# A change to a kernel

A Trainium2 kernel in raw Bass. Each change is traced through the code before it is run; then its result is given, and at the end why.

## The inputs

From the reference program:

~~~python
kernel_name = 'mk_rec_standalone_d1_rec_r8_3a41ec'
~~~

The reference program's inputs, by name, type and shape:

~~~text
r_x: float32 [512, 32, 128]
r_noise: float32 [512, 32, 8]
L0_rec_ln1_w: float32 [128]
L0_rec_ln1_b: float32 [128]
L0_rec_ln2_w: float32 [128]
L0_rec_ln2_b: float32 [128]
L0_rec_Wq: float32 [4, 128, 32]
L0_rec_Wk: float32 [4, 128, 32]
L0_rec_Wv: float32 [4, 128, 32]
L0_rec_Wo: float32 [128, 128]
L0_rec_bo: float32 [128]
L0_rec_Wr: float32 [128, 8]
L0_rec_br: float32 [8]
L0_rec_Wn: float32 [128, 8]
L0_rec_bn: float32 [8]
L0_rec_Wsk: float32 [128, 1]
L0_rec_bsk: float32 [1]
L0_rec_W1: float32 [8, 128, 512]
L0_rec_b1: float32 [8, 512]
L0_rec_W2: float32 [8, 512, 128]
L0_rec_b2: float32 [8, 128]
~~~

## The kernel

This version passes the check below. Parts that the changes do not touch are left out, as marked.

~~~python
from contextlib import ExitStack
import concourse.bass as bass
from concourse import mybir
ALU = mybir.AluOpType
ACT = mybir.ActivationFunctionType
AX = mybir.AxisListType
F32 = mybir.dt.float32
F32R = mybir.dt.float32r
BF16 = mybir.dt.bfloat16
U32 = mybir.dt.uint32
P = 128
EPS = 1e-5
NEG = -1e30
def wait(eng, sem, value):
    if not (isinstance(value, int) and value <= 0):
        eng.wait_ge(sem, value)
def build(nc, x, noise, ln1_w, ln1_b, ln2_w, ln2_b, Wq, Wk, Wv, Wo, bo, Wr, br, Wn, bn, Wsk, bsk,
          W1, b1, W2, b2, out):
    B, T, C = x.shape
    H, _, HS = Wq.shape
    E, _, HF = W1.shape
    K = 2
    N = B * T
    J = 4
    G = J * P
    NG = N // G
    NB = P // T
    CH = HF // P
    MG = K * N // G + E
    ER = N + G
    RW = 132
    LW = 96
    NL = 2 * E + 1
    FAR = 1 << 24
    BLANKS = 5
    SCALE = float(C) ** -0.5
    assert C == P and HS == 32 and T == 32 and H * HS == C and NG % 4 == 0 and MG % 4 == 0
    xt = x.rearrange("b t c -> (b t) c").rearrange("(n p) c -> p n c", p=P)
    noise_t = noise.rearrange("b t e -> (b t) e").rearrange("(n p) e -> p n e", p=P)
    out_t = out.rearrange("b t c -> (b t) c").rearrange("(n p) c -> p n c", p=P)
    rows = nc.dram_tensor("expert_rows", [E * ER + BLANKS * G, RW], F32, kind="Internal").ap()
    results = nc.dram_tensor("expert_results", [K * N, C], F32, kind="Internal").ap()
    results_t = results.rearrange("(k n p) c -> p k n c", k=K, p=P)
    wsplit1 = nc.dram_tensor("split_weights1", [E * P, 2 * HF + CH], F32, kind="Internal").ap()
    wsplit2 = nc.dram_tensor("split_weights2", [E * P, 2 * HF + 1], F32, kind="Internal").ap()
    ctx = ExitStack()
    with ctx:
        def sb(name, shape, dt=F32):
            return ctx.enter_context(nc.sbuf_tensor(name, shape, dt))
        def sem(name):
            return ctx.enter_context(nc.semaphore(name))
        ident = sb("ident", [P, P])
        before = sb("before", [P, P], BF16)
        ones = sb("ones", [P, P], BF16)
        zeros = sb("zeros", [P, P])
        filler = sb("filler", [P, 2 * P], BF16)
        causal = sb("causal", [P, T])
        in_batch = sb("in_batch", [P, NB, T])
# ... lines 59 to 68 left out
        one = sb("one", [P, 1])
        xres = sb("xres", [P, N // P, C])
        noise_sb = sb("noise_sb", [P, N // P, E])
        gates = sb("gates", [P, N // P, K])
        keep = sb("keep", [P, N // P])
        gdiff = sb("gdiff", [P, N // P])
        gexp = sb("gexp", [P, N // P])
        gden = sb("gden", [P, N // P])
        gfirst = sb("gfirst", [P, N // P])
        gsecond = sb("gsecond", [P, N // P])
        fill = sb("fill", [P, E])
        stats = sb("stats", [P, 2, J, 6])
        moments = sb("moments", [P, 2, J, 2])
# ... lines 82 to 88 left out
        z1 = sb("z1", [P, 2, J, C])
        z2 = sb("z2", [P, 2, J, C])
# ... lines 91 to 111 left out
        top = sb("top", [P, J, 8])
# ... lines 113 to 121 left out
        token = sb("token", [P, K, J])
        pay = sb("pay", [P, 2, K, J, RW])
# ... lines 124 to 128 left out
        ends = sb("ends", [P, E])
# ... lines 130 to 144 left out
        blank = sb("blank", [P, J, RW])
# ... lines 146 to 155 left out
        hhi = sb("hhi", [P, CH, G], F32R)
        hlo = sb("hlo", [P, CH, G], F32R)
        yT = sb("yT", [C, G])
        yin = [hhi[:, 0:K], hhi[:, K:2 * K], hlo[:, 0:K], hlo[:, K:2 * K]]
        yin = [y.rearrange("p k (j c) -> p k j c", c=C).bitcast(F32) for y in yin]
        half = z1
        fin = z2
        xg = [pay[:, i // 2, i % 2] for i in range(4)]
        yrow = [(z1, z2)[i // 2][:, i % 2] for i in range(4)]
        ps = ctx.enter_context(nc.psum_tensor("ps", [P, 8, 512], F32))
# ... lines 166 to 182 left out
        s_blank_word = sem("blank_word")
        s_blank_out = sem("blank_out")
        s_pay_zeroed = sem("pay_zeroed")
# ... lines 186 to 210 left out
        s_x1_made = sem("x1_made")
# ... lines 212 to 215 left out
        s_route = sem("route")
# ... lines 217 to 224 left out
        s_table = sem("table")
        s_fill_u = sem("fill_u")
        s_gate_exp = sem("gate_exp")
        s_gate = sem("gate")
        s_pads_out = sem("pads_out")
        s_zeros_set = sem("zeros_set")
        s_results_zeroed = sem("results_zeroed")
        s_e_in0 = sem("e_in0")
        s_e_in1 = sem("e_in1")
        s_e_in2 = sem("e_in2")
# ... lines 235 to 243 left out
        s_words_kept = sem("words_kept")
# ... lines 245 to 255 left out
        s_yrow_copied = sem("yrow_copied")
        s_res_out0 = sem("res_out0")
        s_res_out1 = sem("res_out1")
        s_res_out2 = sem("res_out2")
        s_res_out3 = sem("res_out3")
        s_f_in0 = sem("f_in0")
        s_f_in1 = sem("f_in1")
        s_f_in2 = sem("f_in2")
        s_f_in3 = sem("f_in3")
        s_f_half = sem("f_half")
        s_f_made = sem("f_made")
        s_f_out0 = sem("f_out0")
        s_f_out1 = sem("f_out1")
        x_in, sent = [s_x_in0, s_x_in1], [s_sent0, s_sent1]
        w1_in, w2_in = [s_w1_in0, s_w1_in1, s_w1_in2, s_w1_in3], [s_w2_in0, s_w2_in1, s_w2_in2, s_w2_in3]
        e_in = [s_e_in0, s_e_in1, s_e_in2, s_e_in3]
        res_out = [s_res_out0, s_res_out1, s_res_out2, s_res_out3]
        f_in, f_out = [s_f_in0, s_f_in1, s_f_in2, s_f_in3], [s_f_out0, s_f_out1]
        Y_BANKS = (4, 7)
        NORM = 7
        ROUTE = 18
        SENT = 16 * K * J
        CONSTS = 16 * 11
        TABLE = 16
        pay_u = pay[:].bitcast(U32)
        blank_u = blank[:].bitcast(U32)
        def pair(n, par, per):
            if isinstance(n, int):
                return (n // 2) * per
            return n * (per // 2) - par * (per // 2)
        def quad(n, slot, per):
            if isinstance(n, int):
                return (n // 4) * per
            return n * (per // 4) - slot * (per // 4)
        def blocks(eng, body):
            eng.wait_ge(s_table, TABLE)
            used = eng.value_load(blocks_more[0:1, 0:1], min_val=0, max_val=MG - 4) + 4
            for i in range(4):
                body(i, i)
            with eng.Fori(4, MG - 3, 4) as i:
                with eng.If(i < used):
                    for d in range(4):
                        body(i + d, d)
            return used
        def tiles(a, n):
            return a[:, bass.ds(n * J, J), :]
        def tile(a, n, j):
            return a[:, bass.ds(n * J + j, 1), :]
        def pipeline(eng, step):
            for t in range(-2, 5):
                step(t, t % 2)
            with eng.Fori(5, NG - 4, 2) as t:
                step(t, 1)
                step(t + 1, 0)
            for t in range(NG - 3, NG + 3):
                step(t, t % 2)
        def apart(eng, *waits):
            known = [(q, v if isinstance(v, int) else eng.to_reg(v)) for q, v in waits]
            if not all(isinstance(v, int) for _, v in known):
                eng.wait_ge(s_pool_consts, 1)
            for q, v in known:
                wait(eng, q, v)
        def live(n):
            return not isinstance(n, int) or 0 <= n < NG
        def splits(t):
            at = {**{e - 2: e for e in range(4)}, **{NG - 7 + e: e for e in range(4, E)}}
            return at.get(t) if isinstance(t, int) else None
        def has(i):
            return not isinstance(i, int) or i >= 0
        def upto(n):
            return min(n, NG) if isinstance(n, int) else n
        block = ctx.enter_context(nc.Block())
        @block.sync
        def _(sp):
            def load_x(n, par):
                apart(sp, (s_z1, n - 1))
                sp.dma_start(tiles(xres, n), xt[:, bass.ds(n * J, J), :]).then_inc(x_in[par], 16)
            def zero_results(n):
                sp.dma_start(results[bass.ds(n * K * G, K * G), :].rearrange("(p r) c -> p r c", p=P),
                             zeros[:].unsqueeze(1).to_broadcast([P, K * J, C])).then_inc(s_results_zeroed, 16)
            load_x(0, 0)
            load_x(1, 1)
            sp.dma_start(norm1[:, 0:1], ln1_w.unsqueeze(1)).then_inc(s_consts_in, 16)
            sp.dma_start(norm1[:, 1:2], ln1_b.unsqueeze(1)).then_inc(s_consts_in, 16)
            sp.dma_start(norm2[:, 0:1], ln2_w.unsqueeze(1)).then_inc(s_consts_in, 16)
            sp.dma_start(norm2[:, 1:2], ln2_b.unsqueeze(1)).then_inc(s_consts_in, 16)
            sp.dma_start(wq[:], Wq.rearrange("h c s -> c h s")).then_inc(s_consts_in, 16)
            sp.dma_start(wk[:], Wk.rearrange("h c s -> c h s")).then_inc(s_consts_in, 16)
# ... lines 344 to 351 left out
            sp.dma_start(brouter[:, E:2 * E], bn.partition_broadcast(P)).then_inc(s_biases_in, 16)
            sp.dma_start(brouter[:, 2 * E:NL], bsk.partition_broadcast(P)).then_inc(s_biases_in, 16)
            sp.dma_start(noise_sb[:], noise_t).then_inc(s_noise_in, 16)
            sp.wait_ge(s_zeros_set, 1)
            with sp.Fori(2, NG - 1, 2) as n:
                load_x(n, 0)
                zero_results(n)
                load_x(n + 1, 1)
                zero_results(n + 1)
            zero_results(0)
            zero_results(1)
            with nc.allow_non_contiguous_dma(reason="a few KB of biases"):
                for e in range(E):
                    sp.dma_start(bias_t[:, e, 0:CH], b1[e].rearrange("(k p) -> p k", p=P)).then_inc(s_biases_in, 16)
                    sp.dma_start(bias_t[:, e, CH:CH + 1], b2[e].unsqueeze(1)).then_inc(s_biases_in, 16)
            sp.wait_ge(s_biases_in, 16 * (4 + 2 * E))
            with nc.allow_non_contiguous_dma(reason="a few KB of biases"):
                sp.dma_start(wsplit1.rearrange("(e p) w -> p e w", p=P)[:, :, 2 * HF:],
                             bias_t[:, :, 0:CH]).then_inc(s_bias_out, 16)
                sp.dma_start(wsplit2.rearrange("(e p) w -> p e w", p=P)[:, :, 2 * HF:],
                             bias_t[:, :, CH:CH + 1]).then_inc(s_bias_out, 16)
            sp.wait_ge(s_blank_word, 1)
            for e in range(BLANKS):
                sp.dma_start(rows[E * ER + e * G:E * ER + (e + 1) * G, :].rearrange("(p j) c -> p j c", j=J),
                             blank[:]).then_inc(s_blank_out, 16)
            sp.wait_ge(s_fill_u, 1)
            for e in range(E):
                first = sp.value_load(fill_u[0:1, e:e + 1], min_val=0, max_val=E * ER - G)
                sp.dma_start(rows[bass.ds(first, G), :].rearrange("(p j) c -> p j c", j=J),
                             blank[:]).then_inc(s_pads_out, 16)
            sp.wait_ge(s_blank_out, 16 * BLANKS)
            sp.wait_ge(s_pads_out, 16 * E)
# ... lines 384 to 386 left out
            for q in sent:
                sp.wait_ge(q, SENT * NG // 2)
            def load_block(i, slot):
                row = sp.value_load(rows_at[0:1, bass.ds(i, 1)], min_val=0, max_val=E * ER + (BLANKS - 1) * G)
                at = sp.value_load(weights_at[0:1, bass.ds(i, 1)], min_val=0, max_val=(E - 1) * P)
                apart(sp, (s_x32_made, i - 3),
                          (s_words_kept, i - 3))
                sp.dma_start(xg[slot], rows[bass.ds(row, G), :].rearrange("(p j) c -> p j c", j=J)
                             ).then_inc(e_in[slot], 16)
                apart(sp, (s_yT_made, i - 3))
                sp.dma_start(w1x[:, slot].bitcast(F32), wsplit1[bass.ds(at, P), :]).then_inc(w1_in[slot], 16)
                sp.dma_start(w2x[:, slot].bitcast(F32), wsplit2[bass.ds(at, P), :]).then_inc(w2_in[slot], 16)
            load_block(0, 0)
            used = blocks(sp, lambda i, slot: load_block(i + 1, (slot + 1) % 4))
            apart(sp, *[(q, used * (16 * J // 4)) for q in res_out])
            def load_results(n, slot):
                apart(sp, (s_f_made, n - 3))
                for k in range(K):
                    sp.dma_start(yin[slot][:, k], results_t[:, k, bass.ds(n * J, J), :]).then_inc(f_in[slot], 16)
            for n in range(4):
                load_results(n, n)
            with sp.Fori(4, NG - 3, 4) as n:
                for d in range(4):
                    load_results(n + d, d)
        @block.tensor
        def _(pe):
            def transposes(to, of, ready):
                for j in range(J):
                    m = nc.tensor.transpose(to[:, j * P:(j + 1) * P], of[:, j], ident[:])
                m.then_inc(ready, 1)
            def keep_clock(times):
                for _ in range(times):
                    nc.tensor.matmul(ps[:, 0, 2 * P:4 * P], ones[:], filler[:], start=True, stop=True)
# ... lines 420 to 505 left out
            def rows_in(i, slot):
                pe.wait_ge(e_in[slot], quad(i, slot, 16) + 16)
                wait(pe, s_x32_made, i)
                transposes(ps[:, 5, :], xg[slot][:, :, 0:C], s_xgT_made)
            def rows_out(i):
                wait(pe, s_yT_made, i + 1)
                wait(pe, s_yrow_copied, i)
                transposes(ps[:, 6, :], yT[:].rearrange("c (j p) -> c j p", j=J), s_yrow_made)
            def first_layer(i, slot, c):
                par = slot % 2
                w_hi = w1x[:, slot, c * P:(c + 1) * P]
                w_lo = w1x[:, slot, HF + c * P:HF + (c + 1) * P]
                if c == 0:
                    pe.wait_ge(s_x_lo, i + 1)
                    pe.wait_ge(w1_in[slot], quad(i, slot, 16) + 16)
                wait(pe, s_h_hi, (i - 1) * CH + c + 1)
                nc.tensor.matmul(ps[:, c, :], w_hi, xhi[:, par], start=True, stop=False)
                nc.tensor.matmul(ps[:, c, :], w_hi, xlo[:, par], start=False, stop=False)
                nc.tensor.matmul(ps[:, c, :], w_lo, xhi[:, par], start=False, stop=True).then_inc(s_h_made, 1)
            def second_layer(i, slot, c):
                w_hi = w2x[:, slot, c * P:(c + 1) * P]
                w_lo = w2x[:, slot, HF + c * P:HF + (c + 1) * P]
                if c == 0:
                    pe.wait_ge(w2_in[slot], quad(i, slot, 16) + 16)
                    wait(pe, s_yT_made, i - 1)
                pe.wait_ge(s_h_lo, i * CH + c + 1)
                bank = Y_BANKS[slot % 2]
                nc.tensor.matmul(ps[:, bank, :], w_hi, hhi[:, c], start=(c == 0), stop=False)
                nc.tensor.matmul(ps[:, bank, :], w_lo, hhi[:, c], start=False, stop=False)
                nc.tensor.matmul(ps[:, bank, :], w_hi, hlo[:, c], start=False, stop=(c == CH - 1)).then_inc(s_y_part, 1)
            def experts(i, slot):
                for c in range(CH):
                    if has(i - 1):
                        second_layer(i - 1, (slot - 1) % 4, c)
                    first_layer(i, slot, c)
                    if c == 0 and has(i - 2):
                        rows_out(i - 2)
                    if c == 1:
                        rows_in(i + 1, (slot + 1) % 4)
# ... lines 545 to 555 left out
        def _(act):
            raw = wraw[:].rearrange("p (w f) -> p w f", w=2)
            def load_raw(e):
                act.dma_start(wraw[:, 0:HF], W1[e]).then_inc(s_raw_in, 16)
                act.dma_start(wraw[:, HF:2 * HF].rearrange("p (k c) -> p k c", c=C),
                              W2[e].rearrange("(k p) c -> p k c", p=P)).then_inc(s_raw_in, 16)
            def norm_rows(z, which, n):
                for j in range(J):
                    m = nc.scalar.activation(z[:, j:j + 1], tile(xres, n, j), ACT.Identity,
                                             bias=shift[:, which, j:j + 1], scale=rstd[:, which, j:j + 1])
                return m
            def step(t, par):
# ... lines 568 to 634 left out
                if live(n):
                    wait(act, sent[par], pair(n, par, SENT))
                    nc.scalar.activation(pay[:, par, :, :, 0:C], z2[:, par].unsqueeze(1).to_broadcast([P, K, J, C]),
                                         ACT.Copy).then_inc(s_pay_made, 1)
# ... lines 639 to 645 left out
            act.wait_ge(s_consts_in, CONSTS)
            act.wait_ge(s_pool_consts, 1)
            pipeline(nc.scalar, step)
            act.wait_ge(s_route, NG * ROUTE)
            nc.scalar.activation(gexp[:], gdiff[:], ACT.Exp).then_inc(s_gate_exp, 1)
            def affine_rows(i):
                act.wait_ge(s_xgT_made, i + 1)
                wait(act, s_x_lo, i)
                nc.scalar.activation(x32[:], ps[:, 5, :], ACT.Identity, bias=norm2[:, 1:2],
                                     scale=norm2[:, 0:1]).then_inc(s_x32_made, 1)
            def experts(i, slot):
                for c in range(CH):
                    act.wait_ge(s_h_made, i * CH + c + 1)
                    wait(act, s_h_lo, i * CH + c - 1)
                    b1_c = w1x[:, slot, 2 * HF + c:2 * HF + c + 1].bitcast(F32)
                    nc.scalar.activation(h32[:, c % 2], ps[:, c, :], ACT.Relu, bias=b1_c).then_inc(s_h32_made, 1)
                    wait(act, s_y_part, (i - 1) * CH + c + 1)
                    nc.scalar.activation(hhi[:, c], ps[:, c, :], ACT.Relu, bias=b1_c).then_inc(s_h_hi, 1)
                    if c == 1:
                        affine_rows(i + 1)
            affine_rows(0)
            blocks(nc.scalar, experts)
            def store(n, par):
                act.wait_ge(s_f_made, n + 1)
                act.dma_start(out_t[:, bass.ds(n * J, J), :], fin[:, par]).then_inc(f_out[par], 16)
            with nc.scalar.Fori(0, NG - 1, 2) as n:
                store(n, 0)
                store(n + 1, 1)
            for q in f_out:
                act.wait_ge(q, 16 * NG // 2)
        @block.vector
        def _(dve):
            ev = nc.vector
            def step(t, par):
# ... lines 680 to 684 left out
                if live(n):
                    dve.wait_ge(s_wo_made, n + 1)
                    dve.wait_ge(s_bo_added, n + 1)
                    ev.tensor_tensor(tiles(xres, n), ps[:, 4, :].rearrange("p (j c) -> p j c", j=J), tiles(xres, n),
                                     ALU.add).then_inc(s_x1_made, 1)
                if norms:
                    if live(t + 2):
# ... lines 692 to 745 left out
                if live(n):
                    zn = logit[:, :, E:2 * E]
                    dve.wait_ge(s_noise_log, n + 1)
                    if isinstance(n, int) and n == 0:
                        dve.wait_ge(s_noise_in, 16)
                    ev.scalar_tensor_tensor(spl[:], zn, 0.0, nlog[:], ALU.max, ALU.add).then_inc(s_route, 1)
                    dve.wait_ge(s_route, n * ROUTE + 4)
                    ev.tensor_tensor(nsp[:], spl[:], tiles(noise_sb, n), ALU.mult).then_inc(s_route, 1)
                    dve.wait_ge(s_route, n * ROUTE + 5)
                    ev.tensor_tensor(noisy[:], nsp[:], logit[:, :, 0:E], ALU.add).then_inc(s_route, 1)
                    apart(dve, (s_route, n * ROUTE + 6))
                    for j in range(J):
# ... lines 758 to 760 left out
                    for j in range(J):
                        m = ev.max_index(top_i[:, j], top[:, j], noisy[:, j])
                    m.then_inc(s_route, 1)
                    ev.tensor_tensor(gdiff[:, bass.ds(n * J, J)], top[:, :, 1], top[:, :, 0],
                                     ALU.subtract).then_inc(s_route, 1)
                    dve.wait_ge(s_route, n * ROUTE + 8)
                    ev.scalar_tensor_tensor(top_f[:], top_i[:, :, 0:K].rearrange("p j k -> p k j"), 1.0,
                                            keep[:, bass.ds(n * J, J)].unsqueeze(1).to_broadcast([P, K, J]),
                                            ALU.add, ALU.mult).then_inc(s_route, 1)
                    dve.wait_ge(s_route, n * ROUTE + 10)
                    ev.tensor_tensor(hot[:].rearrange("p k j e -> p (k j) e"),
                                     top_f[:].rearrange("p k j -> p (k j)").unsqueeze(2).to_broadcast([P, K * J, E]),
                                     expert_no[:].unsqueeze(1).to_broadcast([P, K * J, E]),
                                     ALU.is_equal).then_inc(s_route, 1)
                    dve.wait_ge(s_route, n * ROUTE + 11)
                    wait(dve, s_rank_made, n)
                    ev.tensor_tensor(hot_any[:], hot[:, 0], hot[:, 1], ALU.add).then_inc(s_route, 1)
                    ev.tensor_scalar(far[:], keep[:, bass.ds(n * J, J)], -float(FAR), float(FAR), ALU.mult,
                                     ALU.add).then_inc(s_route, 1)
                n = t
                if live(n):
# ... lines 782 to 787 left out
                if live(n):
# ... lines 789 to 800 left out
                    ev.tensor_tensor(rows_of[:, odd].rearrange("p (k j) -> p k j", k=K),
                                     row_sum[:].rearrange("p (k j) -> p k j", k=K),
                                     far[:].unsqueeze(1).to_broadcast([P, K, J]), ALU.add).then_inc(s_route, 1)
                n = t
                if live(n):
# ... lines 806 to 810 left out
                if e is not None:
                    dve.wait_ge(s_cut_high, e + 1)
                    ev.tensor_tensor(wcut[:, :, HF:2 * HF], wraw[:].rearrange("p (w f) -> p w f", w=2),
                                     wcut[:, :, 0:HF].bitcast(F32), ALU.subtract).then_inc(s_cut_low, 1)
            dve.wait_ge(s_pool_consts, 1)
            ev.tensor_reduce(causal[:], in_batch[:].rearrange("p b u -> p u b"), AX.X, ALU.add).then_inc(s_causal_made, 1)
            dve.wait_ge(s_causal_made, 1)
            dve.wait_ge(s_biases_in, 16 * 4)
            pipeline(nc.vector, step)
            dve.wait_ge(s_route, NG * ROUTE)
            ev.tensor_copy(fill_u[:], fill[:]).then_inc(s_fill_u, 1)
            ev.tensor_tensor(count[:], fill[:], region_no[:], ALU.subtract).then_inc(s_table, 1)
            dve.wait_ge(s_table, 1)
            ev.tensor_tensor(over[:], count[:].unsqueeze(2).to_broadcast([P, E, NG]),
                             steps512[:].unsqueeze(1).to_broadcast([P, E, NG]), ALU.is_gt).then_inc(s_table, 1)
            dve.wait_ge(s_table, 2)
            ev.tensor_reduce(blocks_of[:], over[:], AX.X, ALU.add).then_inc(s_table, 1)
            dve.wait_ge(s_table, 3)
            ev.tensor_tensor(ends3[:], below[:], blocks_of[:].unsqueeze(1).to_broadcast([P, E, E]),
                             ALU.mult).then_inc(s_table, 1)
            dve.wait_ge(s_table, 4)
            ev.tensor_reduce(ends[:], ends3[:], AX.X, ALU.add).then_inc(s_table, 1)
            ev.tensor_scalar(jump[:], blocks_of[:], float(-G), float(ER), ALU.mult, ALU.add).then_inc(s_table, 1)
            dve.wait_ge(s_table, 6)
# ... lines 835 to 840 left out
            dve.wait_ge(s_table, 9)
            ev.tensor_reduce(row_part[:], past_jump[:], AX.X, ALU.add).then_inc(s_table, 1)
            ev.tensor_scalar(weights_at[:], exp_f[:], float(E - 1), float(P), ALU.min, ALU.mult).then_inc(s_table, 1)
            dve.wait_ge(s_table, 11)
            ev.scalar_tensor_tensor(rows_at[:], block_no[:], float(G), row_part[:], ALU.mult,
                                    ALU.add).then_inc(s_table, 1)
            ev.tensor_tensor(fours_used[:], fours[:], ends[:, E - 1:E].to_broadcast([P, MG // 4]),
                             ALU.is_lt).then_inc(s_table, 1)
            dve.wait_ge(s_table, 13)
            ev.tensor_reduce(fours_sum[:], fours_used[:], AX.X, ALU.add).then_inc(s_table, 1)
            dve.wait_ge(s_table, 14)
            ev.tensor_scalar(fours_sum[:], fours_sum[:], 1.0, 4.0, ALU.max, ALU.mult).then_inc(s_table, 1)
            dve.wait_ge(s_table, 15)
            ev.tensor_scalar(blocks_more[:], fours_sum[:], -4.0, None, ALU.add).then_inc(s_table, 1)
            dve.wait_ge(s_gate_exp, 1)
            ev.tensor_scalar(gden[:], gexp[:], 1.0, None, ALU.add).then_inc(s_gate, 1)
            dve.wait_ge(s_gate, 1)
            ev.reciprocal(gfirst[:], gden[:]).then_inc(s_gate, 1)
            dve.wait_ge(s_gate, 2)
            ev.tensor_tensor(gates[:, :, 0], gfirst[:], keep[:], ALU.mult).then_inc(s_gate, 1)
            ev.tensor_tensor(gsecond[:], gexp[:], gfirst[:], ALU.mult).then_inc(s_gate, 1)
            dve.wait_ge(s_gate, 4)
            ev.tensor_tensor(gates[:, :, 1], gsecond[:], keep[:], ALU.mult).then_inc(s_gate, 1)
            dve.wait_ge(s_gate, 5)
            def split_rows(i, par):
                dve.wait_ge(s_x32_made, i + 1)
                wait(dve, s_h_made, (i - 1) * CH)
                ev.tensor_copy(xhi[:, par], x32[:]).then_inc(s_x_hi, 1)
                dve.wait_ge(s_x_hi, i + 1)
                ev.tensor_tensor(xlo[:, par], x32[:], xhi[:, par].bitcast(F32), ALU.subtract).then_inc(s_x_lo, 1)
            def copy_yT(i, slot):
                dve.wait_ge(s_y_part, (i + 1) * CH)
                wait(dve, s_yrow_made, i)
                ev.tensor_scalar(yT[:], ps[:, Y_BANKS[slot % 2], :], w2x[:, slot, 2 * HF:2 * HF + 1].bitcast(F32), None,
                                 ALU.add).then_inc(s_yT_made, 1)
            def copy_rows(i, slot):
                dve.wait_ge(s_yrow_made, i + 1)
                wait(dve, res_out[slot], quad(i, slot, 16 * J))
                ev.tensor_copy(yrow[slot].rearrange("p j c -> p (j c)"), ps[:, 6, :]).then_inc(s_yrow_copied, 1)
            def keep_words(i, slot):
                dve.wait_ge(e_in[slot], quad(i, slot, 16) + 16)
                wait(dve, res_out[slot], quad(i, slot, 16 * J))
                ev.tensor_copy(words[:, slot], xg[slot][:, :, C].bitcast(U32)).then_inc(s_words_kept, 1)
            def experts(i, slot):
                par = slot % 2
                for c in range(CH):
                    if c == 3 and has(i - 1):
                        copy_yT(i - 1, (slot - 1) % 4)
                    dve.wait_ge(s_h_hi, i * CH + c + 1)
                    wait(dve, s_y_part, (i - 1) * CH + c + 1)
                    ev.tensor_tensor(hlo[:, c], h32[:, c % 2], hhi[:, c].bitcast(F32), ALU.subtract).then_inc(s_h_lo, 1)
                    if c == 0 and has(i - 2):
                        copy_rows(i - 2, (slot - 2) % 4)
                    if c == 1:
                        split_rows(i + 1, 1 - par)
                keep_words(i + 1, (slot + 1) % 4)
            split_rows(0, 0)
            keep_words(0, 0)
            used = blocks(nc.vector, experts)
            copy_rows(used - 2, 2)
            copy_yT(used - 1, 3)
            copy_rows(used - 1, 3)
            def combine(n, slot):
                par = slot % 2
                dve.wait_ge(f_in[slot], quad(n, slot, 16 * K) + 16 * K)
                for j in range(J):
                    m = ev.scalar_tensor_tensor(half[:, par, j:j + 1], yin[slot][:, 0, j:j + 1],
                                                tile(gates, n, j)[:, 0, 0:1], tile(xres, n, j), ALU.mult, ALU.add)
                m.then_inc(s_f_half, 1)
                dve.wait_ge(s_f_half, n + 1)
                wait(dve, f_out[par], pair(n, par, 16))
                for j in range(J):
                    m = ev.scalar_tensor_tensor(fin[:, par, j:j + 1], yin[slot][:, 1, j:j + 1],
                                                tile(gates, n, j)[:, 0, 1:2], half[:, par, j:j + 1], ALU.mult, ALU.add)
                m.then_inc(s_f_made, 1)
            for n in range(4):
                combine(n, n)
            with nc.vector.Fori(4, NG - 3, 4) as n:
                for d in range(4):
                    combine(n + d, d)
        @block.gpsimd
        def _(pool):
            g = nc.gpsimd
# ... lines 924 to 928 left out
            g.memset(ones[:], 1.0)
            g.memset(one[:], 1.0)
            g.memset(filler[:], 1.0)
            g.memset(zeros[:], 0.0).then_inc(s_zeros_set, 1)
            g.iota(expert_no[:], [[1, E]], base=1, channel_multiplier=0, allow_small_or_imprecise_dtypes=True)
            g.iota(fill[:], [[ER, E]], base=0, channel_multiplier=0, allow_small_or_imprecise_dtypes=True)
            g.iota(region_no[:], [[ER, E]], base=0, channel_multiplier=0, allow_small_or_imprecise_dtypes=True)
            g.iota(steps512[:], [[G, NG]], base=0, channel_multiplier=0, allow_small_or_imprecise_dtypes=True)
            g.iota(fours[:], [[4, MG // 4]], base=0, channel_multiplier=0, allow_small_or_imprecise_dtypes=True)
            g.iota(block_no[:], [[1, MG + 1]], base=0, channel_multiplier=0, allow_small_or_imprecise_dtypes=True)
            pool.wait_ge(s_ident_set, 1)
            g.affine_select(ident[:], ident[:], pattern=[[-1, P]], compare_op=ALU.not_equal, fill=1.0, base=0,
                            channel_multiplier=1)
            pool.wait_ge(s_mask_set, 3)
            g.affine_select(in_batch[:], in_batch[:], pattern=[[-T, NB], [-1, T]], compare_op=ALU.is_ge, fill=NEG,
                            base=0, channel_multiplier=1).then_inc(s_batch_mask, 1)
            pool.wait_ge(s_batch_mask, 1)
            g.affine_select(in_batch[:], in_batch[:], pattern=[[-T, NB], [0, T]], compare_op=ALU.is_ge, fill=0.0,
                            base=0, channel_multiplier=1)
            g.affine_select(before[:], before[:], pattern=[[1, P]], compare_op=ALU.is_gt, fill=0.0, base=0,
                            channel_multiplier=-1)
            g.affine_select(below[:], below[:], pattern=[[1, E], [-1, E]], compare_op=ALU.is_ge, fill=0.0, base=0,
                            channel_multiplier=0).then_inc(s_pool_consts, 1)
            g.iota(token[:], [[N, K], [P, J]], base=0, channel_multiplier=1,
                   allow_small_or_imprecise_dtypes=True).then_inc(s_token_next, 1)
            g.memset(pay[:], 0.0).then_inc(s_pay_zeroed, 1)
            g.memset(blank[:], 0.0).then_inc(s_blank_set, 1)
            pool.wait_ge(s_blank_set, 1)
            g.iota(blank_u[:, :, C:C + 1], [[0, J]], base=FAR, channel_multiplier=0).then_inc(s_blank_word, 1)
            def step(t, par):
                odd = 1 - par
                n = t + 2
                if live(n):
                    apart(pool, (s_z1, n + 1))
                    g.tensor_tensor(tiles(xres, n), tiles(xres, n), bo_row[:].unsqueeze(1).to_broadcast([P, J, C]),
                                    ALU.add).then_inc(s_bo_added, 1)
                n = t
                if live(n):
                    apart(pool, (s_p_inv, n + 1),
                                (s_pT_made, n))
                    g.tensor_tensor(pn[:], probs[:], prec[:].unsqueeze(3).to_broadcast([P, H, J, T]),
                                    ALU.mult).then_inc(s_p_norm, 1)
                n = t - 3
                if live(n):
                    apart(pool, (sent[odd], pair(n, odd, SENT)),
                                (s_token_next, n + 1))
                    g.tensor_copy(pay_u[:, odd, :, :, C], token[:]).then_inc(s_word_made, 1)
                    apart(pool, (s_word_made, n + 1))
                    g.tensor_scalar(token[:], token[:], float(G), None, ALU.add).then_inc(s_token_next, 1)
                    apart(pool, (s_route, n * ROUTE + 18),
                                (s_pay_made, n + 1))
                    for k in range(K):
                        for j in range(J):
                            g.indirect_dma_start(rows, bass.IndirectOffsetOnAxis(
                                ap=rows_of[:, odd, k * J + j:k * J + j + 1], axis=0),
                                pay[:, odd, k, j, :], None, bounds_check=E * ER - 1,
                                oob_is_err=False).then_inc(sent[odd], 16)
            pool.wait_ge(s_pay_zeroed, 1)
            pool.wait_ge(s_biases_in, 16 * 4)
            pipeline(nc.gpsimd, step)
            def scatter(i, slot):
                apart(pool, (s_yrow_copied, i + 1))
                for j in range(J):
                    g.indirect_dma_start(results, bass.IndirectOffsetOnAxis(
                        ap=words[:, slot, j:j + 1], axis=0),
                        yrow[slot][:, j, :], None, bounds_check=K * N - 1,
                        oob_is_err=False).then_inc(res_out[slot], 16)
            def experts(i, slot):
                if has(i - 2):
                    scatter(i - 2, (slot - 2) % 4)
            pool.wait_ge(s_results_zeroed, 16 * NG)
            used = blocks(nc.gpsimd, experts)
            scatter(used - 2, 2)
            scatter(used - 1, 3)
_INS = ['r_x', 'r_noise', 'L0_rec_ln1_w', 'L0_rec_ln1_b', 'L0_rec_ln2_w', 'L0_rec_ln2_b', 'L0_rec_Wq', 'L0_rec_Wk',
        'L0_rec_Wv', 'L0_rec_Wo', 'L0_rec_bo', 'L0_rec_Wr', 'L0_rec_br', 'L0_rec_Wn', 'L0_rec_bn', 'L0_rec_Wsk',
        'L0_rec_bsk', 'L0_rec_W1', 'L0_rec_b1', 'L0_rec_W2', 'L0_rec_b2']
def kernel(**inputs):
# ... lines 1007 to 1012 left out
    for name in _INS:
        a = _np.ascontiguousarray(inputs[name])
        arrays[f"in_{name}"] = a
        args.append(nc.dram_tensor(f"in_{name}", a.shape, _mybir.dt.from_np(a.dtype), kind="ExternalInput").ap())
    out = nc.dram_tensor("out_0", inputs['r_x'].shape, _mybir.dt.float32, kind="ExternalOutput").ap()
    build(nc, *args, out)
    r = _run(nc, [arrays], core_ids=[0])
    return r.results[0]["out_0"]
~~~

## The check

Each version is built for the chip and then run in the instruction-level simulator with its race detector on. The run must end, and the outputs must be finite and agree with the reference within bounds. A version can fail by a data race, a semaphore race, a deadlock, NaN or inf, wrong values, a read of memory that it has not written, or a refusal by the build. The simulator fills memory that was never written with NaN and refuses most reads of bytes that still belong to an earlier tile. The race detector takes semaphore waits and drains, with what follows from them, as order. Queue order serves between TensorE's matmuls and transposes, except in the row-tile case below; on another engine it does not order a compute instruction's write after an earlier compute instruction's read, whatever the distance. It also counts as data races, when nothing orders them, two engines on one PSUM bank and 32-partition quadrant, reads included; two matmuls from different row tiles of one tiling mode into one bank and quadrant; and two Pool instructions in which different Q7 cores both read or both write the same 16 partitions, the cores being counted from each operand's start partition. A wait on an engine's compute instruction covers its earlier compute instructions. Most reads of SBUF or PSUM bytes last written under another tensor's name are refused, padding included.

## Change 1, to the kernel above

~~~diff
--- before.py
+++ after.py
@@ -33,14 +33,13 @@
     NL = 2 * E + 1
     FAR = 1 << 24
     BLANKS = 5
+    BEHIND = 4
     SCALE = float(C) ** -0.5
     assert C == P and HS == 32 and T == 32 and H * HS == C and NG % 4 == 0 and MG % 4 == 0
     xt = x.rearrange("b t c -> (b t) c").rearrange("(n p) c -> p n c", p=P)
     noise_t = noise.rearrange("b t e -> (b t) e").rearrange("(n p) e -> p n e", p=P)
-    out_t = out.rearrange("b t c -> (b t) c").rearrange("(n p) c -> p n c", p=P)
+    out_t = out[0:N, :].rearrange("(n p) c -> p n c", p=P)
     rows = nc.dram_tensor("expert_rows", [E * ER + BLANKS * G, RW], F32, kind="Internal").ap()
-    results = nc.dram_tensor("expert_results", [K * N, C], F32, kind="Internal").ap()
-    results_t = results.rearrange("(k n p) c -> p k n c", k=K, p=P)
     wsplit1 = nc.dram_tensor("split_weights1", [E * P, 2 * HF + CH], F32, kind="Internal").ap()
     wsplit2 = nc.dram_tensor("split_weights2", [E * P, 2 * HF + 1], F32, kind="Internal").ap()
     ctx = ExitStack()
@@ -52,7 +51,6 @@
         ident = sb("ident", [P, P])
         before = sb("before", [P, P], BF16)
         ones = sb("ones", [P, P], BF16)
-        zeros = sb("zeros", [P, P])
         filler = sb("filler", [P, 2 * P], BF16)
         causal = sb("causal", [P, T])
         in_batch = sb("in_batch", [P, NB, T])
@@ -69,13 +67,7 @@
         one = sb("one", [P, 1])
         xres = sb("xres", [P, N // P, C])
         noise_sb = sb("noise_sb", [P, N // P, E])
-        gates = sb("gates", [P, N // P, K])
         keep = sb("keep", [P, N // P])
-        gdiff = sb("gdiff", [P, N // P])
-        gexp = sb("gexp", [P, N // P])
-        gden = sb("gden", [P, N // P])
-        gfirst = sb("gfirst", [P, N // P])
-        gsecond = sb("gsecond", [P, N // P])
         fill = sb("fill", [P, E])
         stats = sb("stats", [P, 2, J, 6])
         moments = sb("moments", [P, 2, J, 2])
@@ -156,10 +148,10 @@
         hhi = sb("hhi", [P, CH, G], F32R)
         hlo = sb("hlo", [P, CH, G], F32R)
         yT = sb("yT", [C, G])
-        yin = [hhi[:, 0:K], hhi[:, K:2 * K], hlo[:, 0:K], hlo[:, K:2 * K]]
-        yin = [y.rearrange("p k (j c) -> p k j c", c=C).bitcast(F32) for y in yin]
-        half = z1
-        fin = z2
+        gate_e = sb("gate_e", [P, 4, J, 2])
+        gate_d = sb("gate_d", [P, J])
+        gate_r = sb("gate_r", [P, J])
+        gate = sb("gate", [P, 4, J])
         xg = [pay[:, i // 2, i % 2] for i in range(4)]
         yrow = [(z1, z2)[i // 2][:, i % 2] for i in range(4)]
         ps = ctx.enter_context(nc.psum_tensor("ps", [P, 8, 512], F32))
@@ -225,10 +217,11 @@
         s_table = sem("table")
         s_fill_u = sem("fill_u")
         s_gate_exp = sem("gate_exp")
+        s_gate_den = sem("gate_den")
+        s_gate_inv = sem("gate_inv")
         s_gate = sem("gate")
         s_pads_out = sem("pads_out")
-        s_zeros_set = sem("zeros_set")
-        s_results_zeroed = sem("results_zeroed")
+        s_x1_out = sem("x1_out")
         s_e_in0 = sem("e_in0")
         s_e_in1 = sem("e_in1")
         s_e_in2 = sem("e_in2")
@@ -258,19 +251,10 @@
         s_res_out1 = sem("res_out1")
         s_res_out2 = sem("res_out2")
         s_res_out3 = sem("res_out3")
-        s_f_in0 = sem("f_in0")
-        s_f_in1 = sem("f_in1")
-        s_f_in2 = sem("f_in2")
-        s_f_in3 = sem("f_in3")
-        s_f_half = sem("f_half")
-        s_f_made = sem("f_made")
-        s_f_out0 = sem("f_out0")
-        s_f_out1 = sem("f_out1")
         x_in, sent = [s_x_in0, s_x_in1], [s_sent0, s_sent1]
         w1_in, w2_in = [s_w1_in0, s_w1_in1, s_w1_in2, s_w1_in3], [s_w2_in0, s_w2_in1, s_w2_in2, s_w2_in3]
         e_in = [s_e_in0, s_e_in1, s_e_in2, s_e_in3]
         res_out = [s_res_out0, s_res_out1, s_res_out2, s_res_out3]
-        f_in, f_out = [s_f_in0, s_f_in1, s_f_in2, s_f_in3], [s_f_out0, s_f_out1]
         Y_BANKS = (4, 7)
         NORM = 7
         ROUTE = 18
@@ -330,9 +314,9 @@
             def load_x(n, par):
                 apart(sp, (s_z1, n - 1))
                 sp.dma_start(tiles(xres, n), xt[:, bass.ds(n * J, J), :]).then_inc(x_in[par], 16)
-            def zero_results(n):
-                sp.dma_start(results[bass.ds(n * K * G, K * G), :].rearrange("(p r) c -> p r c", p=P),
-                             zeros[:].unsqueeze(1).to_broadcast([P, K * J, C])).then_inc(s_results_zeroed, 16)
+            def store_x1(n):
+                sp.wait_ge(s_x1_made, n + 1)
+                sp.dma_start(out_t[:, bass.ds(n * J, J), :], tiles(xres, n)).then_inc(s_x1_out, 16)
             load_x(0, 0)
             load_x(1, 1)
             sp.dma_start(norm1[:, 0:1], ln1_w.unsqueeze(1)).then_inc(s_consts_in, 16)
@@ -352,14 +336,13 @@
             sp.dma_start(brouter[:, E:2 * E], bn.partition_broadcast(P)).then_inc(s_biases_in, 16)
             sp.dma_start(brouter[:, 2 * E:NL], bsk.partition_broadcast(P)).then_inc(s_biases_in, 16)
             sp.dma_start(noise_sb[:], noise_t).then_inc(s_noise_in, 16)
-            sp.wait_ge(s_zeros_set, 1)
-            with sp.Fori(2, NG - 1, 2) as n:
+            for n in range(2, BEHIND + 2):
+                load_x(n, n % 2)
+            with sp.Fori(BEHIND + 2, NG - 1, 2) as n:
                 load_x(n, 0)
-                zero_results(n)
+                store_x1(n - BEHIND - 2)
                 load_x(n + 1, 1)
-                zero_results(n + 1)
-            zero_results(0)
-            zero_results(1)
+                store_x1(n - BEHIND - 1)
             with nc.allow_non_contiguous_dma(reason="a few KB of biases"):
                 for e in range(E):
                     sp.dma_start(bias_t[:, e, 0:CH], b1[e].rearrange("(k p) -> p k", p=P)).then_inc(s_biases_in, 16)
@@ -374,6 +357,10 @@
             for e in range(BLANKS):
                 sp.dma_start(rows[E * ER + e * G:E * ER + (e + 1) * G, :].rearrange("(p j) c -> p j c", j=J),
                              blank[:]).then_inc(s_blank_out, 16)
+            sp.dma_start(out[N:N + G, :].rearrange("(p j) c -> p j c", j=J),
+                         blank[:, :, 0:C]).then_inc(s_x1_out, 16)
+            for n in range(NG - BEHIND - 2, NG):
+                store_x1(n)
             sp.wait_ge(s_fill_u, 1)
             for e in range(E):
                 first = sp.value_load(fill_u[0:1, e:e + 1], min_val=0, max_val=E * ER - G)
@@ -390,7 +377,8 @@
                 row = sp.value_load(rows_at[0:1, bass.ds(i, 1)], min_val=0, max_val=E * ER + (BLANKS - 1) * G)
                 at = sp.value_load(weights_at[0:1, bass.ds(i, 1)], min_val=0, max_val=(E - 1) * P)
                 apart(sp, (s_x32_made, i - 3),
-                          (s_words_kept, i - 3))
+                          (s_words_kept, i - 3),
+                          (s_gate_exp, i - 3))
                 sp.dma_start(xg[slot], rows[bass.ds(row, G), :].rearrange("(p j) c -> p j c", j=J)
                              ).then_inc(e_in[slot], 16)
                 apart(sp, (s_yT_made, i - 3))
@@ -398,16 +386,8 @@
                 sp.dma_start(w2x[:, slot].bitcast(F32), wsplit2[bass.ds(at, P), :]).then_inc(w2_in[slot], 16)
             load_block(0, 0)
             used = blocks(sp, lambda i, slot: load_block(i + 1, (slot + 1) % 4))
+            apart(sp, (w1_in[0], used * 4 + 16), (w2_in[0], used * 4 + 16))
             apart(sp, *[(q, used * (16 * J // 4)) for q in res_out])
-            def load_results(n, slot):
-                apart(sp, (s_f_made, n - 3))
-                for k in range(K):
-                    sp.dma_start(yin[slot][:, k], results_t[:, k, bass.ds(n * J, J), :]).then_inc(f_in[slot], 16)
-            for n in range(4):
-                load_results(n, n)
-            with sp.Fori(4, NG - 3, 4) as n:
-                for d in range(4):
-                    load_results(n + d, d)
         @block.tensor
         def _(pe):
             def transposes(to, of, ready):
@@ -646,8 +626,10 @@
             act.wait_ge(s_consts_in, CONSTS)
             act.wait_ge(s_pool_consts, 1)
             pipeline(nc.scalar, step)
-            act.wait_ge(s_route, NG * ROUTE)
-            nc.scalar.activation(gexp[:], gdiff[:], ACT.Exp).then_inc(s_gate_exp, 1)
+            def gate_rows(i, slot):
+                act.wait_ge(e_in[slot], quad(i, slot, 16) + 16)
+                wait(act, s_gate, i - 3)
+                nc.scalar.activation(gate_e[:, slot], xg[slot][:, :, C + 1:C + 3], ACT.Exp).then_inc(s_gate_exp, 1)
             def affine_rows(i):
                 act.wait_ge(s_xgT_made, i + 1)
                 wait(act, s_x_lo, i)
@@ -663,16 +645,11 @@
                     nc.scalar.activation(hhi[:, c], ps[:, c, :], ACT.Relu, bias=b1_c).then_inc(s_h_hi, 1)
                     if c == 1:
                         affine_rows(i + 1)
+                    if c == 2:
+                        gate_rows(i + 1, (slot + 1) % 4)
             affine_rows(0)
+            gate_rows(0, 0)
             blocks(nc.scalar, experts)
-            def store(n, par):
-                act.wait_ge(s_f_made, n + 1)
-                act.dma_start(out_t[:, bass.ds(n * J, J), :], fin[:, par]).then_inc(f_out[par], 16)
-            with nc.scalar.Fori(0, NG - 1, 2) as n:
-                store(n, 0)
-                store(n + 1, 1)
-            for q in f_out:
-                act.wait_ge(q, 16 * NG // 2)
         @block.vector
         def _(dve):
             ev = nc.vector
@@ -761,8 +738,11 @@
                     for j in range(J):
                         m = ev.max_index(top_i[:, j], top[:, j], noisy[:, j])
                     m.then_inc(s_route, 1)
-                    ev.tensor_tensor(gdiff[:, bass.ds(n * J, J)], top[:, :, 1], top[:, :, 0],
-                                     ALU.subtract).then_inc(s_route, 1)
+                    wait(dve, sent[odd], pair(n, odd, SENT))
+                    second = top[:, :, 1].unsqueeze(1).to_broadcast([P, K, J])
+                    first = top[:, :, 0].unsqueeze(1).to_broadcast([P, K, J])
+                    ev.tensor_tensor(pay[:, odd, 1, :, C + 2], top[:, :, 1], top[:, :, 0], ALU.subtract)
+                    ev.tensor_tensor(pay[:, odd, :, :, C + 1], second, first, ALU.subtract).then_inc(s_route, 1)
                     dve.wait_ge(s_route, n * ROUTE + 8)
                     ev.scalar_tensor_tensor(top_f[:], top_i[:, :, 0:K].rearrange("p j k -> p k j"), 1.0,
                                             keep[:, bass.ds(n * J, J)].unsqueeze(1).to_broadcast([P, K, J]),
@@ -815,6 +795,7 @@
             dve.wait_ge(s_pool_consts, 1)
             ev.tensor_reduce(causal[:], in_batch[:].rearrange("p b u -> p u b"), AX.X, ALU.add).then_inc(s_causal_made, 1)
             dve.wait_ge(s_causal_made, 1)
+            dve.wait_ge(s_pay_zeroed, 1)
             dve.wait_ge(s_biases_in, 16 * 4)
             pipeline(nc.vector, step)
             dve.wait_ge(s_route, NG * ROUTE)
@@ -852,16 +833,6 @@
             ev.tensor_scalar(fours_sum[:], fours_sum[:], 1.0, 4.0, ALU.max, ALU.mult).then_inc(s_table, 1)
             dve.wait_ge(s_table, 15)
             ev.tensor_scalar(blocks_more[:], fours_sum[:], -4.0, None, ALU.add).then_inc(s_table, 1)
-            dve.wait_ge(s_gate_exp, 1)
-            ev.tensor_scalar(gden[:], gexp[:], 1.0, None, ALU.add).then_inc(s_gate, 1)
-            dve.wait_ge(s_gate, 1)
-            ev.reciprocal(gfirst[:], gden[:]).then_inc(s_gate, 1)
-            dve.wait_ge(s_gate, 2)
-            ev.tensor_tensor(gates[:, :, 0], gfirst[:], keep[:], ALU.mult).then_inc(s_gate, 1)
-            ev.tensor_tensor(gsecond[:], gexp[:], gfirst[:], ALU.mult).then_inc(s_gate, 1)
-            dve.wait_ge(s_gate, 4)
-            ev.tensor_tensor(gates[:, :, 1], gsecond[:], keep[:], ALU.mult).then_inc(s_gate, 1)
-            dve.wait_ge(s_gate, 5)
             def split_rows(i, par):
                 dve.wait_ge(s_x32_made, i + 1)
                 wait(dve, s_h_made, (i - 1) * CH)
@@ -876,11 +847,21 @@
             def copy_rows(i, slot):
                 dve.wait_ge(s_yrow_made, i + 1)
                 wait(dve, res_out[slot], quad(i, slot, 16 * J))
-                ev.tensor_copy(yrow[slot].rearrange("p j c -> p (j c)"), ps[:, 6, :]).then_inc(s_yrow_copied, 1)
+                dve.wait_ge(s_gate, i + 1)
+                ev.tensor_tensor(yrow[slot], ps[:, 6, :].rearrange("p (j c) -> p j c", c=C),
+                                 gate[:, slot].unsqueeze(2).to_broadcast([P, J, C]),
+                                 ALU.mult).then_inc(s_yrow_copied, 1)
             def keep_words(i, slot):
                 dve.wait_ge(e_in[slot], quad(i, slot, 16) + 16)
                 wait(dve, res_out[slot], quad(i, slot, 16 * J))
                 ev.tensor_copy(words[:, slot], xg[slot][:, :, C].bitcast(U32)).then_inc(s_words_kept, 1)
+            def make_gates(i, slot):
+                dve.wait_ge(s_gate_exp, i + 1)
+                ev.tensor_scalar(gate_d[:], gate_e[:, slot, :, 0], 1.0, None, ALU.add).then_inc(s_gate_den, 1)
+                dve.wait_ge(s_gate_den, i + 1)
+                ev.reciprocal(gate_r[:], gate_d[:]).then_inc(s_gate_inv, 1)
+                dve.wait_ge(s_gate_inv, i + 1)
+                ev.tensor_tensor(gate[:, slot], gate_r[:], gate_e[:, slot, :, 1], ALU.mult).then_inc(s_gate, 1)
             def experts(i, slot):
                 par = slot % 2
                 for c in range(CH):
@@ -894,30 +875,14 @@
                     if c == 1:
                         split_rows(i + 1, 1 - par)
                 keep_words(i + 1, (slot + 1) % 4)
+                make_gates(i + 1, (slot + 1) % 4)
             split_rows(0, 0)
             keep_words(0, 0)
+            make_gates(0, 0)
             used = blocks(nc.vector, experts)
             copy_rows(used - 2, 2)
             copy_yT(used - 1, 3)
             copy_rows(used - 1, 3)
-            def combine(n, slot):
-                par = slot % 2
-                dve.wait_ge(f_in[slot], quad(n, slot, 16 * K) + 16 * K)
-                for j in range(J):
-                    m = ev.scalar_tensor_tensor(half[:, par, j:j + 1], yin[slot][:, 0, j:j + 1],
-                                                tile(gates, n, j)[:, 0, 0:1], tile(xres, n, j), ALU.mult, ALU.add)
-                m.then_inc(s_f_half, 1)
-                dve.wait_ge(s_f_half, n + 1)
-                wait(dve, f_out[par], pair(n, par, 16))
-                for j in range(J):
-                    m = ev.scalar_tensor_tensor(fin[:, par, j:j + 1], yin[slot][:, 1, j:j + 1],
-                                                tile(gates, n, j)[:, 0, 1:2], half[:, par, j:j + 1], ALU.mult, ALU.add)
-                m.then_inc(s_f_made, 1)
-            for n in range(4):
-                combine(n, n)
-            with nc.vector.Fori(4, NG - 3, 4) as n:
-                for d in range(4):
-                    combine(n + d, d)
         @block.gpsimd
         def _(pool):
             g = nc.gpsimd
@@ -929,7 +894,6 @@
             g.memset(ones[:], 1.0)
             g.memset(one[:], 1.0)
             g.memset(filler[:], 1.0)
-            g.memset(zeros[:], 0.0).then_inc(s_zeros_set, 1)
             g.iota(expert_no[:], [[1, E]], base=1, channel_multiplier=0, allow_small_or_imprecise_dtypes=True)
             g.iota(fill[:], [[ER, E]], base=0, channel_multiplier=0, allow_small_or_imprecise_dtypes=True)
             g.iota(region_no[:], [[ER, E]], base=0, channel_multiplier=0, allow_small_or_imprecise_dtypes=True)
@@ -949,12 +913,12 @@
                             channel_multiplier=-1)
             g.affine_select(below[:], below[:], pattern=[[1, E], [-1, E]], compare_op=ALU.is_ge, fill=0.0, base=0,
                             channel_multiplier=0).then_inc(s_pool_consts, 1)
-            g.iota(token[:], [[N, K], [P, J]], base=0, channel_multiplier=1,
+            g.iota(token[:], [[0, K], [P, J]], base=0, channel_multiplier=1,
                    allow_small_or_imprecise_dtypes=True).then_inc(s_token_next, 1)
             g.memset(pay[:], 0.0).then_inc(s_pay_zeroed, 1)
             g.memset(blank[:], 0.0).then_inc(s_blank_set, 1)
             pool.wait_ge(s_blank_set, 1)
-            g.iota(blank_u[:, :, C:C + 1], [[0, J]], base=FAR, channel_multiplier=0).then_inc(s_blank_word, 1)
+            g.iota(blank_u[:, :, C:C + 1], [[1, J]], base=N, channel_multiplier=J).then_inc(s_blank_word, 1)
             def step(t, par):
                 odd = 1 - par
                 n = t + 2
@@ -988,15 +952,17 @@
             pipeline(nc.gpsimd, step)
             def scatter(i, slot):
                 apart(pool, (s_yrow_copied, i + 1))
+                if has(i - 1):
+                    apart(pool, (res_out[(slot - 1) % 4], quad(i - 1, (slot - 1) % 4, 16 * J) + 16 * J))
                 for j in range(J):
-                    g.indirect_dma_start(results, bass.IndirectOffsetOnAxis(
+                    g.indirect_dma_start(out, bass.IndirectOffsetOnAxis(
                         ap=words[:, slot, j:j + 1], axis=0),
-                        yrow[slot][:, j, :], None, bounds_check=K * N - 1,
-                        oob_is_err=False).then_inc(res_out[slot], 16)
+                        yrow[slot][:, j, :], None, bounds_check=N + G - 1,
+                        compute_op=ALU.add).then_inc(res_out[slot], 16)
             def experts(i, slot):
                 if has(i - 2):
                     scatter(i - 2, (slot - 2) % 4)
-            pool.wait_ge(s_results_zeroed, 16 * NG)
+            pool.wait_ge(s_x1_out, 16 * (NG + 1))
             used = blocks(nc.gpsimd, experts)
             scatter(used - 2, 2)
             scatter(used - 1, 3)
@@ -1014,7 +980,9 @@
         a = _np.ascontiguousarray(inputs[name])
         arrays[f"in_{name}"] = a
         args.append(nc.dram_tensor(f"in_{name}", a.shape, _mybir.dt.from_np(a.dtype), kind="ExternalInput").ap())
-    out = nc.dram_tensor("out_0", inputs['r_x'].shape, _mybir.dt.float32, kind="ExternalOutput").ap()
+    shape = inputs['r_x'].shape
+    rows = shape[0] * shape[1]
+    out = nc.dram_tensor("out_0", (rows + 512, shape[2]), _mybir.dt.float32, kind="ExternalOutput").ap()
     build(nc, *args, out)
     r = _run(nc, [arrays], core_ids=[0])
-    return r.results[0]["out_0"]
+    return r.results[0]["out_0"][:rows].reshape(shape)
~~~

### Trace

1. The diff in order.
- Constants: `BEHIND = 4`; `out_t` now covers `out[0:N]`; `results`, `zeros`, `gates`, the `g*` tiles, `yin`, `half` and `fin` go. `gate_e`, `gate_d`, `gate_r`, `gate` arrive.
- Semaphores: `s_gate_den`, `s_gate_inv`, `s_x1_out` arrive; `s_zeros_set`, `s_results_zeroed` and the `s_f_*` go.
- SP: `store_x1`, a new load loop, a blank store to `out[N:N+G]`, one more wait in `load_block`, and final waits on `w1_in[0]` and `w2_in[0]`.
- ACT: `gate_rows`; the store loop goes.
- DVE: logit differences go into `pay` columns C+1 and C+2; `make_gates`; `copy_rows` multiplies by `gate`; `combine` goes.
- Pool: token words lose the N offset; blank words become N+J*p+j; scatters accumulate into `out`, each after the last.
- Host: `out` gains 512 rows, which are cut off again.

2. x1 stores. Initial loads cover 0..5, then `Fori(6, NG-1, 2)` loads n, n+1 and stores n-6, n-5. The first trip stores 0 and 1; the last, n=NG-2, stores NG-8 and NG-7. `range(NG - BEHIND - 2, NG)` stores NG-6..NG-1. That is NG stores plus the blank one, matching `pool.wait_ge(s_x1_out, 16 * (NG + 1))`. Each store waits `s_x1_made` at n+1, after which no printed line writes that `xres` tile. With six tiles loaded beyond a stored one in the loop, and all tiles loaded before the tail, the x1 pipeline's lookahead is fed, so SP does not starve it.

3. Could bias DMAs now meet `s_biases_in` at 64 too early? The `bias_t` loads still follow the loop, whose waits need z1 and x1 progress. DVE and Pool passed their `16 * 4` waits before entering the pipeline that gives it.

4. Gate values. Both k get d = second-first in C+1. Only k=1 gets d in C+2; for k=0 the memset leaves 0. Thus `gate_e` holds exp(d) and either 1 or exp(d), and the product is 1/(1+exp(d)) or exp(d)/(1+exp(d)), the old gates. d is at most 0, so exp stays finite. The old `keep` factor is carried by `far`: a dropped token's row is out of bounds in `rows`, so it contributes nothing, as before.

5. Writes into `pay`. ACT writes 0:C, Pool writes C, DVE writes C+1 and C+2: disjoint bytes. DVE waits `s_pay_zeroed` for the memset and `sent[odd]` at `pair(n, odd, SENT)` for the DMA readers of n-2. The first write has no increment; the second write's increment comes later on DVE and covers it. Pool waits `n * ROUTE + 18` before sending. One route increment replaces one, so 18 stands.

6. Can the new `sent[odd]` wait close a cycle? The line setting n for routing is left out; the index `odd` gives an odd offset, and z2 is handled by ACT under `par` before it, consistent with t-3. Then DVE step t waits for sends of t-5, which Pool makes in step t-2. That needs z1 of tile t and `s_p_inv` at t-1, likely both from DVE step t-2. No cycle there; the omitted assignment leaves a small doubt.

7. ACT `gate_rows(i, slot)`: it waits `e_in`, then `s_gate` at i-3, which is `make_gates(i-4)`, the last reader of `gate_e[slot]`. `load_block(i)` waits `s_gate_exp` at i-3, so `gate_rows(i-4)` has read xg[slot] before the overwrite. Block 0 has its own call; in `experts(used-1)` gate_rows(used) reads block `used`, which SP loads.

8. DVE reuse. Does `reciprocal` overwrite `gate_r` while the previous product reads it? DVE waits `s_gate_den` at i+1 first; that instruction follows the previous product on DVE, and the wait covers earlier ones. The same wait covers the old `copy_rows` reading `gate[slot]`. `gate_d` was last read by the reciprocal, awaited through `s_gate_inv`. RAW pairs have waits on den, inv and gate.

9. `copy_rows(i)` waits `s_gate` at i+1. It runs in experts(i+2) at c=0; `make_gates(i)` ran at the end of experts(i-1). The tail `copy_rows(used-1)` needs count used; used+1 are made. The operands are one PSUM tensor and one SBUF broadcast, within the Trainium skill's PSUM page, which permits VectorE at most one tensor input from PSUM.

10. Removed ACT wait `s_route`, NG*ROUTE: `affine_rows(0)` waits `s_xgT_made`, which follows `e_in`, SP's sent waits and hence all routing. On DVE, removing the `s_gate` waits removes only waits on removed tiles; `s_table` still reaches 16.

11. Accumulating scatters. The Trainium skill's DMA page warns that duplicate indices in one DMA lose addends, and that an accumulate beside another access of the same bytes loses writes.
- Within a block one expert is served, so a token occurs at most once; pad rows carry words N+p*J+j, and a block covers at most 512 consecutive pad or blank rows, hence distinct words even when cyclically shifted. Thus the four DMAs of a scatter name disjoint rows.
- Between blocks, scatter i waits `res_out[(slot - 1) % 4]` at `quad(i - 1, ...) + 64`. For i=1: res_out[0] at 64. For i=5: res_out[0] at 128. For used-2 in slot 2: (used-3)*16-16+64 = 16*used on res_out[1], which is used/4 blocks of 64.
- The x1 stores precede all through `s_x1_out`.

12. Bounds and bytes. Token words are n*512+128j+p, matching `out_t`; the largest is N-1, and the blanks end at N+511, equal to `bounds_check`. So losing `oob_is_err=False` meets no out-of-bounds index. All N+512 rows are written before an accumulate reads them. The accumulate is issued from GpSimd, which the DMA page requires.

13. Ending. `w1_in[0]` receives loads 0, 4, ..., used: (used/4+1)*16 = used*4+16, as written. All `res_out` counts are awaited, so output writes finish. SBUF use shrinks in the printed allocations.

14. Weighing: no fault followed from a printed line. The riskiest new access is the read-modify-write of one token's row by its two experts' blocks; the `res_out[(slot - 1) % 4]` wait in `scatter` orders it, and distinct words cover the rest. The forecast is a pass, with residual doubt on the unseen routing offset and the builder's handling of `compute_op`.

Verdict before the run: it passes the check (chance of passing: 82 in 100).

### Result

The version passed the check. It also gave the right result on a Trainium2 chip.

## Why change 1 passed

A near version failed with a semaphore race:

~~~text
SemaphoreRace: The program ends on core 0 but no engine of the core is ordered after these semaphore increments. Wait for each on core 0 before the program ends (a plain Pool drain also waits for Pool's own DMAs):
  semaphore $171 w1_in0: SP (I-686) (incremented it to 144)
  semaphore $175 w2_in0: SP (I-691) (incremented it to 144)
~~~

From that version to this one:

~~~diff
--- before.py
+++ after.py
@@ -387,4 +387,5 @@
             load_block(0, 0)
             used = blocks(sp, lambda i, slot: load_block(i + 1, (slot + 1) % 4))
+            apart(sp, (w1_in[0], used * 4 + 16), (w2_in[0], used * 4 + 16))
             apart(sp, *[(q, used * (16 * J // 4)) for q in res_out])
         @block.tensor
~~~

The easiest place to break was the end of the program. SP prefetches one block beyond the last: `blocks(sp, lambda i, slot: load_block(i + 1, (slot + 1) % 4))` loads block `used` into slot 0, while PE's `first_layer` and `second_layer` wait on `w1_in[slot]` and `w2_in[slot]` only for blocks below `used`. No compute engine waits for that last pair.

The near version's message shows 144 on `w1_in0` and `w2_in0`. As `used * 4 + 16`, that gives `used` = 32: slot 0 is loaded for blocks 0, 4, ..., 32, nine loads of 16. PE's highest slot-0 wait is for block 28, 7*16+16 = 128. The one line that differs, `apart(sp, (w1_in[0], used * 4 + 16), (w2_in[0], used * 4 + 16))`, waits for 144 on both. The last `e_in` needs no such line: `keep_words` and `gate_rows` wait for it.

The rule comes from the message: some engine must be ordered after each DMA's increment before the program ends. In the kernel before the change the `load_results` DMAs, now removed, followed on SP's queue, and `combine` waited on `f_in`. Likely their completion covered the prefetch: by the Trainium skill's DMA page, a semaphore increment lands only after earlier writes of the same SDMA engine.

The trace in hindsight. The forecast was right. Step 13 decided it: "(used/4+1)*16 = used*4+16" recounts to 144 at `used` = 32, the near version's figure. It did not say that no other engine waits for the prefetched block's weights, which is why the line is needed, and step 14 ranked the accumulating scatters as riskier.

Step 11's count holds too: for block `used-2`, (used-3)*16-16+64 = 16*used, that is `used`/4 blocks of 64.

Step 6 rested on left-out lines: the routing offset, and who makes `s_z1` ("both from DVE step t-2"); ACT makes it, by `norm_rows`, after DVE's norms of that step. The pass settles the deadlock doubt and the builder's handling of `compute_op` for this check; the separate chip run gave the right result.

To carry over. When a change removes the last DMAs and waits of a kernel with a prefetch loop, list the semaphores of the prefetch whose last increment no consumer waits for, and check that some engine waits for their full final count before the program ends.
